# A change to a kernel

A Trainium2 kernel in raw Bass. Each change is traced through the code before it is run; then its result is given, and at the end why.

## The kernel

This version passes the check below. Parts that the changes do not touch are left out, as marked.

~~~python
from contextlib import ExitStack
import concourse.bass as bass
import numpy as np
from concourse import mybir
ALU = mybir.AluOpType
ACT = mybir.ActivationFunctionType
F32 = mybir.dt.float32
F32R = mybir.dt.float32r
AX_X = mybir.AxisListType.X
P = 128
B, NQ, DIM = 2, 64, 256
TOK = B * NQ
NCTX, CTX = 1024, 512
KT = DIM // P
CT = CTX // P
KEYT = NCTX // P
H0, DH0 = 16, 64
INNER = H0 * DH0
PAIRS = H0 // 2
HA = 4
F, E = 1024, 8
FT = F // P
H1, DH1 = 16, 16
DIN, DST, NH, HD = 512, 128, 8, 64
CONV, TAPS = DIN + 2 * DST, 4
CHT = CONV // P
PAD = NQ + TAPS - 1
POOL, SD, RETDIM = 50, 64, 16
UNIT = 2048
UNITS = (["wq", "wk0", "wk1", "wv0", "wv1", "wout", "att", "f1b"] + [f"f1e{e}" for e in range(E)]
         + ["f2b"] + [f"f2e{e}" for e in range(E)] + ["xat", "mb1", "mb2", "mb3"]
         + [f"m1e{e}" for e in range(E)] + [f"m2e{e}" for e in range(E)])
RELEASE = {u: n + 1 for n, u in enumerate(UNITS)}
NR, NA, NB, NC = 4, 5, 4, 4
CONST = {}
COLS = {}
VECS = {}
def _lay(table, items):
    at = 0
    for name, n in items:
        table[name] = (at, at + n)
        at += n
    return at
NCONST = _lay(CONST, [("ident", P), ("ones", P), ("same", P), ("causal", P), ("tie", P), ("neg", P),
                      ("hmask", 8), ("neghalf", 1), ("dec", E), ("fold", NQ), ("headof", 2)])
NCOLS = _lay(COLS, [("gate_b1", KT), ("conv_w", CHT * TAPS), ("conv_b", CHT), ("nk", 1), ("gw2", KT * E),
                    ("wr", KT * E)])
NVECS = _lay(VECS, [("ln_scale", DIM), ("ln_bias", DIM), ("ln_g", DIM), ("ln_b", DIM), ("bo", DIM),
                    ("qk_gamma", 2 * DH0), ("gate_b2", E), ("nv", DH0), ("b_proj", DIM), ("norm_w", DIM),
                    ("gnorm_w", DIN), ("dt_bias", NH), ("A_log", NH), ("D_param", NH), ("sw2", SD), ("br", E)])
BIAS1, BIAS2 = (0, F), (F, F + DIM)
NROWS = F + DIM
N_RSQRT, RSQRT_QK = 11, 4
ROWT = B * PAIRS
GROUPS = ROWT // 2
CHUNKS, CHUNK = 16, 1024
TURN = PAIRS
SPLIT_AT = {0: (4, 5), 1: (6,), 2: (7,), TURN - 1: (8, 9), TURN: (12, 13), TURN + 1: (14,), TURN + 2: (15,)}
SPLIT_AT_Q = {(b, 2 * k + 1): n for b, first in ((0, 0), (1, 10)) for k, n in enumerate(range(first, 4 + 8 * b))}
def plan_places():
    last, plan = {}, []
    def put(unit, place, after=None):
        need = RELEASE[last[place]] if place in last else 0
        if after:
            need = max(need, RELEASE[after])
        last[place] = unit
        plan.append((unit, place, need))
# ... lines 68 to 74 left out
        put(unit, place, after="wout" if n < len(cycle) and place >= NR else None)
# ... lines 76 to 80 left out
PLAN = plan_places()
PLACE = {unit: place for unit, place, _ in PLAN}
LANDED = {unit: 16 * sum(1 for _, q, _ in PLAN[:n + 1] if q == place) for n, (unit, place, _) in enumerate(PLAN)}
def bc(ap, axis, n):
    shape = list(ap.shape)
    shape.insert(axis, n)
    return ap.unsqueeze(axis).to_broadcast(shape)
def cut(base, at, *free):
    n = 1
    for f in free:
        n *= f
    ap = base[:, at:at + n]
    if len(free) == 1:
        return ap
    axes = "abcd"[:len(free)]
    return ap.rearrange(f"p ({' '.join(axes)}) -> p {' '.join(axes)}", **dict(zip(axes, free)))
ONCE = {
    "tensor_made": [
        "null_ps", "out0_ps", "qkT_ps", "simA_ps", "ptA_ps", "pvA_ps", "outA_ps", "gh_ps", "g_ps",
        "qk1_ps", "v1_ps", "o1tok_ps", "out1_ps", "xbc_ps", "dt_ps", "z_ps", "decay_ps", "G_ps",
        "xs_ps", "ym_ps", "ygT_ps", "y_tok_ps", "sc_ps", "pq_ps", "km_ps", "vm_ps", "lg_ps",
        "scT_ps", "rank_ps", "pmT_ps", "ret_ps", "retT_ps", "gate_ps", "route_ps", "maskT_ps"],
    "scalar_made": [
        "sq_ready", "qkT_sb", "simA_exp", "ptA_sb", "gT_sb", "expA", "xbc_sbA", "dte",
        "conv_tanh", "z_tanh", "dtl", "ex_ready", "gm_ready", "ygT_sb", "pq_sb", "sct", "km_sb",
        "vm_sb", "pm_exp", "pmT_sb", "retT_sb", "gate_tanh", "rz", "maskT_sb"],
    "vector_made": [
        "null_sb", "nv_ready", "qk_ready", "simA_max", "probsA", "hm_ready", "k1_sb", "o1_ready", "xbc_sbV",
        "dtn_ready", "conv_done", "dtA_ready", "xs_act", "M_ready", "yg_ready", "scz", "scb_ready",
        "cmp_ready", "lmax", "pm_ready", "ret_sb", "mask_ready", "dm_ready", "rneg", "result"],
}
def perceiver_kernel(nc, x_in, ctx_in, ctxT_in, units_in, const_in, cols_in, vecs_in, rows_in, gate_in, out):
    with ExitStack() as stack:
        def sb(name, *free):
            return stack.enter_context(nc.sbuf_tensor(name, [P, *free], F32))
        names = {}
        def ev(name):
            if name not in names:
                names[name] = stack.enter_context(nc.semaphore(name))
            return names[name]
        ticked = {kind: [] for kind in ONCE}
        def made(name):
            kind = next(k for k, results in ONCE.items() if name in results)
            return ev(kind), ONCE[kind].index(name) + 1
        def tick(name):
            kind = next(k for k, results in ONCE.items() if name in results)
            ticked[kind].append(name)
            assert ticked[kind] == ONCE[kind][:len(ticked[kind])], "ONCE is not in the program's order"
            return ev(kind), 1
        with ExitStack() as pairs:
            def pair(name, *free):
                return [pairs.enter_context(nc.sbuf_tensor(name + half, [P, *free], F32R)) for half in ("_hi", "_lo")]
            CXT = pair("ctx_turned", CT, NCTX)
            CXN = pair("ctx_split", KEYT, CTX)
            QP = pair("q_keys", CT, PAIRS, P)
            PT = pair("probs_turned", KEYT, 2 * P)
        ctxmem = sb("ctxmem", (NB + NC) * UNIT)
        ctxT = cut(ctxmem, 0, B, KT, NCTX)
        ctxN = cut(ctxmem, B * KT * NCTX, B, KEYT, DIM)
        arena = sb("arena", 8 * UNIT)
        fixed = sb("fixed", NR * UNIT)
        pbuf = sb("pbuf", 4 * 1152)
        work = sb("work", PAIRS * TOK)
# ... lines 144 to 149 left out
        xn = sb("xn", DIM)
        xT = sb("xT", KT, TOK)
        vsb = sb("vsb", DIM)
        small = sb("small", 320)
        def c_(name):
            return const[:, CONST[name][0]:CONST[name][1]]
        def p_(name):
            return cols[:, COLS[name][0]:COLS[name][1]]
        def v_(name):
            return vecs[:, VECS[name][0]:VECS[name][1]]
        def unit(name):
            n = PLACE[name]
            if n < NR:
                return fixed[:, n * UNIT:(n + 1) * UNIT]
            if n < NR + NA:
                return arena[:, (n - NR) * UNIT:(n - NR + 1) * UNIT]
            n = (n - NR - NA + NC) % (NB + NC)
            return ctxmem[:, n * UNIT:(n + 1) * UNIT]
        ident = c_("ident")
        cw = p_("conv_w").rearrange("p (t k) -> p t k", t=CHT)
        W = [stack.enter_context(nc.psum_tensor(f"W{n}", [P, 1024], F32)) for n in range(4)]
        def bank(n):
            return W[n // 2][:, 512 * (n % 2):512 * (n % 2) + 512]
# ... lines 173 to 186 left out
        z1 = cut(small, 192, B * PAIRS, 2)
        z1s, rinv1 = cut(small, 224, B * PAIRS), cut(small, 240, B * PAIRS)
        dta, dtm, dtn, dte = (cut(small, 256 + 8 * n, NH) for n in range(4))
        dt, expA, dtA, dtAn = (cut(small, 128 + 8 * n, NH) for n in range(4))
# ... lines 191 to 200 left out
        QB = [cut(work, 0, PAIRS, P), cut(pbuf, 3072, PAIRS, P)]
        NVL = cut(vsb, 0, 2, DH0)
        DW = [cut(hn, P * n, 2, NQ) for n in range(2)]
        gatew = cut(pbuf, 4096, KT, DIM)
        scr = arena[:, NA * UNIT:]
        QK, QKT, PA = cut(scr, 0, 512), cut(scr, 512, 4, TOK), cut(scr, 1024, HA, TOK)
        SA, PTA, SQ = cut(scr, 1536, HA, NQ), cut(scr, 1792, HA, TOK), cut(scr, 2304, 512)
        XE = cut(scr, 0, E, KT, TOK)
        U, UT = cut(scr, 2048, F), cut(scr, 3072, FT, TOK)
        HG, HM, GT = cut(scr, 4096, KT, TOK), cut(scr, 4352, KT, B * E), cut(scr, 4400, TOK)
        DM, MASKT, ACC = cut(scr, 4096, E * TOK), cut(scr, 5120, TOK), cut(scr, 5248, DIM)
        QZ = cut(scr, 0, 2, B, 8, NQ)
        PT1 = [cut(scr, 2048 + 1152 * n, 9, TOK) for n in range(2)]
        SELF, O1, K1 = cut(scr, 4352, B, PAIRS, NQ), cut(scr, 5376, B, PAIRS, 2, DH1), cut(scr, 5888, 2, TOK)
        probs1 = cut(pbuf, 0, 4, 1152)
        Q1 = cut(work, 0, 2, TOK)
        XP, C1 = cut(scr, 0, CHT, B, PAD), cut(scr, 832, CHT, TOK)
        XC, TH = cut(scr, 1600, CHT, TOK), cut(scr, 2368, CHT * TOK)
        ZS, ZT, XS = cut(scr, 3136, DIN), cut(scr, 3648, DIN), cut(scr, 4160, DIN)
        DTX, Y2, GM = cut(scr, 4672, DIN), cut(scr, 5184, DIN), cut(scr, 5696, TOK)
        DX = cut(scr, 0, DIN)
        EX, MT = cut(pbuf, 0, NH, TOK), cut(pbuf, 1024, NH, TOK)
        YG, YGT = cut(pbuf, 2048, DIN), cut(pbuf, 2560, 4, TOK)
        PQ, KM, VM = cut(pbuf, 3072, 2, TOK), cut(pbuf, 3328, TOK), cut(pbuf, 3456, DIM)
        SCB, SCT, CMP, CMP2, KEEP, KEEPS = (cut(pbuf, 3712 + P * n, P) for n in range(6))
        LG, PEN, PM, PMT = (cut(work, P * n, P) for n in range(4))
        RET, RETT = cut(work, 512, DIM), cut(work, 768, KT, TOK)
# ... lines 228 to 233 left out
        def bank67(kind, n):
            return bank(6 + uses67.index((kind, n)) % 2)
        def qp_bank(b, j):
            ps = bank(j % 4) if b == 0 else bank67("ql_sb", PAIRS + j)
            return ps.rearrange("p (c m) -> p c m", c=CT)
        def chunk_of(n, part):
            k = n % 4
            return CXT[part][:, k, :] if n % 8 < 4 else CXN[part][:, 2 * k:2 * k + 2, :]
        def stage_of(n):
            return stage[n % 2] if n % 8 < 4 else stage[n % 2].rearrange("p (t c) -> p t c", t=2)
        def f32(ap):
            return ap.bitcast(F32)
# ... lines 246 to 250 left out
            def load(n):
                name, place, used = PLAN[n]
                if used:
                    sync.wait_ge(ev("units_used"), used)
                sync.dma_start(unit(name), units_in[UNITS.index(name)]).then_inc(ev(f"place{place}"), 16)
# ... lines 256 to 274 left out
            def load_chunk(n):
                b, k = n // 8, n % 4
                if n >= 2:
                    pool.wait_ge(ev("ctx_lo"), n - 1)
                if n % 8 < 4:
                    pool.dma_start(stage[n % 2], ctxT_in[b, k * P:(k + 1) * P]).then_inc(ev(f"chunk{n % 2}"), 16)
                else:
                    pool.dma_start(stage[n % 2].rearrange("p (t c) -> p t c", t=2),
                                   ctx_in[b, 2 * k * P:2 * (k + 1) * P].rearrange("(t p) c -> p t c", p=P))\
                        .then_inc(ev(f"chunk{n % 2}"), 16)
# ... lines 285 to 289 left out
                pool.tensor_tensor(dst, src, c_("neghalf").to_broadcast([P, wide]), ALU.pow)\
# ... lines 291 to 309 left out
        def _(act):
            turned = [0]
            def keep_xT(ps):
                turned[0] += 1
                act.wait_ge(ev("xT_ps"), turned[0])
                act.copy(xT[:, :, :], ps[:, 0:DIM].rearrange("p (k t) -> p k t", k=KT)).then_inc(ev("xT_sb"), 1)
            def hidden(n, func):
                for hf in range(2):
                    act.wait_ge(ev("pre_ps"), 2 * n + hf + 1)
                    act.activation(U[:, hf * 512:(hf + 1) * 512], bank(4 + hf), func).then_inc(ev("u_ready"), 1)
# ... lines 320 to 325 left out
            def keep_hi(n):
                act.wait_ge(ev(f"chunk{n % 2}"), 16 * (n // 2 + 1))
                if n == 8:
                    act.wait_ge(ev("sim_done"), TURN)
                if n == 12:
                    act.wait_ge(ev("op_ps"), CT * GROUPS // 2)
                act.copy(chunk_of(n, 0), stage_of(n)).then_inc(ev("ctx_hi"), 1)
            def keep_q_hi(b):
                if b:
                    act.wait_ge(ev("sim_done"), TURN)
                for j in range(PAIRS):
                    act.wait_ge(ev("qp_ps"), b * PAIRS + j + 1)
                    act.copy(QP[0][:, :, j, :], qp_bank(b, j)).then_inc(ev("qh_sb"), 1)
                    if (b, j) in SPLIT_AT_Q:
                        keep_hi(SPLIT_AT_Q[b, j])
            def keep_probs_hi(r):
                for c in range(2):
                    act.wait_ge(ev("pt_ps"), 2 * r + c + 1)
                    act.copy(PT[0][:, 4 * c:4 * c + 4, (r % 2) * P:(r % 2 + 1) * P],
                             bank(4 + c).rearrange("p (t m) -> p t m", t=4)).then_inc(ev("ph_sb"), 1)
            def keep_op(g):
                for c in range(CT):
                    act.wait_ge(ev("op_ps"), CT * g + c + 1)
                    if g >= 2 and c == 0:
                        act.wait_ge(ev("oT_ps"), g - 1)
                    act.copy(op[g % 2][:, c], bank67("op_sb", CT * g + c)[:, 0:2 * P].rearrange("p (h q) -> p h q", h=4))\
                        .then_inc(ev("op_sb"), 1)
            def softmax0(r):
                for n in SPLIT_AT.get(r, ()):
                    keep_hi(n)
                act.wait_ge(ev("negm_ready"), r + 1)
                if r >= 2:
                    act.wait_ge(ev("pt_ps"), 2 * (r - 1))
                act.activation(probs0[:, r % 2, :], W[r % 2][:, :], ACT.Exp, bias=negm[:, r:r + 1],
                               accum_out=stat[:, r, 1:2]).then_inc(ev("exp_done"), 1)
                act.activation(stat[:, r, 0:1], null_s[:, r:r + 1], ACT.Exp, bias=negm[:, r:r + 1])\
                    .then_inc(ev("p0_done"), 1)
                act.wait_ge(ev("rinv_ready"), r + 1)
                act.mul(probs0[:, r % 2, :], probs0[:, r % 2, :], rinv0[:, r:r + 1]).then_inc(ev("probs_ready"), 1)
# ... lines 365 to 381 left out
            act.wait_ge(ev("qkv_ps"), 1)
            act.activation(SQ, bank(2), ACT.Square).then_inc(*tick("sq_ready"))
            act.wait_ge(ev("qkv_ps"), 2)
            act.copy(vsb[:, :], bank(3)[:, 0:DIM]).then_inc(ev("v_sb"), 1)
            act.wait_ge(*made("qkT_ps"))
            act.copy(QKT, bank(4).rearrange("p (t m) -> p t m", t=4)).then_inc(*tick("qkT_sb"))
            act.wait_ge(*made("simA_max"))
            act.activation(SA, SA, ACT.Exp, scale=DH0 ** -0.5).then_inc(*tick("simA_exp"))
            act.wait_ge(*made("ptA_ps"))
            act.copy(PTA, bank(7).rearrange("p (t m) -> p t m", t=4)).then_inc(*tick("ptA_sb"))
            keep_xT(bank(1))
            keep_xT(bank(0))
# ... lines 394 to 398 left out
            act.wait_ge(ev("gT_ps"), 1)
            act.copy(GT[0:E + 1, :], bank(3)[0:E + 1, 0:TOK]).then_inc(*tick("gT_sb"))
            hidden(0, ACT.Gelu_apprx_tanh)
            keep_xT(bank(4))
            act.wait_ge(*made("v1_ps"))
            act.copy(vsb[:, :], bank(6)[:, 0:DIM]).then_inc(ev("v_sb"), 1)
            act.wait_ge(ev("self_ps"), 1)
            act.copy(SELF[:, 0], bank(4).rearrange("p (j q) -> p j q", j=PAIRS)).then_inc(ev("self_sb"), 1)
            act.wait_ge(ev("pads_zero"), 4)
            for r in range(ROWT + 2):
                if r >= 2:
                    q = r - 2
                    for n, (t, bk) in enumerate(((0, 4), (6, 7))):
                        act.wait_ge(ev("pt1_ps"), 3 * q + (1, 3)[n])
                        if q >= 2:
                            act.wait_ge(ev("pv1_ps"), q - 1)
                        act.copy(PT1[q % 2][:, t:t + 3, :], bank(bk)[:, 0:3 * P].rearrange("p (t m) -> p t m", t=3))\
                            .then_inc(ev("pt1_sbA"), 1)
                if r < ROWT:
# ... lines 418 to 420 left out
                    if r >= 4:
                        act.wait_ge(ev("pt1_ps"), 3 * (r - 3))
                    act.activation(probs1[:, r % 4, 0:NCTX], W[r % 2][:, :], ACT.Exp, bias=negm[:, m:m + 1],
                                   accum_out=z1[:, m, 0:1]).then_inc(ev("exp1_ctx"), 1)
                    act.activation(probs1[:, r % 4, NCTX + NQ * b:NCTX + NQ * (b + 1)], SELF[:, b, j, :], ACT.Exp,
                                   bias=negm[:, m:m + 1], accum_out=z1[:, m, 1:2]).then_inc(ev("exp1_done"), 1)
            keep_xT(bank(4))
            act.activation(expA, v_("A_log"), ACT.Exp).then_inc(*tick("expA"))
            keep_xT(bank(0))
            act.wait_ge(*made("xbc_ps"))
            act.copy(XP[:, 4:6, :, TAPS - 1:], bank(3)[:, 0:2 * TOK].rearrange("p (t b q) -> p t b q", t=2, b=B))\
                .then_inc(*tick("xbc_sbA"))
            act.wait_ge(*made("xbc_sbA"))
            act.wait_ge(*made("xbc_sbV"))
            for t in range(CHT):
                act.activation(C1[:, t, :].rearrange("p (b q) -> p b q", b=B), XP[:, t, :, TAPS - 1:], ACT.Identity,
                               bias=p_("conv_b")[:, t:t + 1], scale=cw[:, t, TAPS - 1:TAPS]).then_inc(ev("tap3"), 1)
            act.wait_ge(*made("dtn_ready"))
            act.activation(dte, dtn, ACT.Exp).then_inc(*tick("dte"))
            act.wait_ge(*made("conv_done"))
            act.activation(TH, C1.rearrange("p t m -> p (t m)"), ACT.Tanh, scale=0.5).then_inc(*tick("conv_tanh"))
            act.wait_ge(*made("z_ps"))
            act.activation(ZT, bank(4), ACT.Tanh, scale=0.5).then_inc(*tick("z_tanh"))
            act.wait_ge(*made("dte"))
            act.activation(dte, dte, ACT.Ln, bias=1.0).then_inc(*tick("dtl"))
            act.wait_ge(*made("decay_ps"))
            act.activation(EX, W[1][:, :].rearrange("p (h t) -> p h t", h=NH), ACT.Exp).then_inc(*tick("ex_ready"))
            act.wait_ge(*made("G_ps"))
            act.mul(GM, bank(6)[:, 0:TOK], 0.25).then_inc(*tick("gm_ready"))
            act.wait_ge(*made("ygT_ps"))
            act.copy(YGT, bank(0).rearrange("p (t m) -> p t m", t=4)).then_inc(*tick("ygT_sb"))
            keep_xT(bank(0))
            act.wait_ge(*made("pq_ps"))
            act.copy(PQ[0:SD], bank(2)[0:SD, 0:2 * TOK].rearrange("p (n t) -> p n t", n=2)).then_inc(*tick("pq_sb"))
            act.wait_ge(*made("scz"))
            act.activation(sct, scz, ACT.Tanh, scale=0.5).then_inc(*tick("sct"))
            act.wait_ge(*made("km_ps"))
            act.copy(KM[0:SD, :], bank(3)[0:SD, 0:TOK]).then_inc(*tick("km_sb"))
            act.wait_ge(*made("vm_ps"))
            act.copy(VM, bank(4)[:, 0:DIM]).then_inc(*tick("vm_sb"))
            act.wait_ge(*made("lmax"))
            act.activation(PM, LG, ACT.Exp, bias=lmax, accum_out=zsum).then_inc(*tick("pm_exp"))
            act.wait_ge(*made("pmT_ps"))
            act.copy(PMT, bank(0)[:, 0:P]).then_inc(*tick("pmT_sb"))
            act.wait_ge(*made("retT_ps"))
            act.copy(RETT, bank(3)[:, 0:DIM].rearrange("p (k t) -> p k t", k=KT)).then_inc(*tick("retT_sb"))
            act.wait_ge(*made("gate_ps"))
            act.activation(GTH, bank(6)[:, 0:DIM], ACT.Tanh, scale=0.5).then_inc(*tick("gate_tanh"))
# ... lines 469 to 479 left out
        def _(dve):
            steps, asked, given = [0], [0], [0]
            def step(ins):
                steps[0] += 1
                ins.then_inc(ev("vector_step"), 1)
                dve.wait_ge(ev("vector_step"), steps[0])
            def rsqrt(ins):
                asked[0] += 1
                ins.then_inc(ev("var_ready"), 1)
                dve.wait_ge(ev("rstd_ready"), asked[0])
            def norm(src, dst, eps):
                step(dve.bn_stats(st6, src))
                step(dve.bn_aggr(mv, st6))
                rsqrt(dve.tensor_scalar(ve, mv[:, 1:2], eps, None, ALU.add))
                return dve.tensor_scalar(dst, src, mv[:, 0:1], rstd, ALU.subtract, ALU.mult)
            def give(ins):
                given[0] += 1
                ins.then_inc(ev("xn_ready"), 1)
            def use_hidden(n):
                for hf in range(2):
                    dve.wait_ge(ev("uT_ps"), 2 * n + hf + 1)
                    dve.tensor_copy(UT[:, 4 * hf:4 * hf + 4, :], bank(6 + hf).rearrange("p (t m) -> p t m", t=4))\
                        .then_inc(ev("uT_sb"), 1)
# ... lines 503 to 512 left out
            def keep_lo(n):
                dve.wait_ge(ev("ctx_hi"), n + 1)
                dve.tensor_tensor(chunk_of(n, 1), stage_of(n), f32(chunk_of(n, 0)), ALU.subtract)\
                    .then_inc(ev("ctx_lo"), 1)
            def keep_q_lo(b):
                for j in range(PAIRS):
                    dve.wait_ge(ev("qh_sb"), b * PAIRS + j + 1)
                    dve.tensor_tensor(QP[1][:, :, j, :], qp_bank(b, j), f32(QP[0][:, :, j, :]), ALU.subtract)\
                        .then_inc(ev("ql_sb"), 1)
                    if (b, j) in SPLIT_AT_Q:
                        keep_lo(SPLIT_AT_Q[b, j])
            def keep_probs_lo(r):
                for c in range(2):
                    dve.wait_ge(ev("ph_sb"), 2 * r + c + 1)
                    at = (slice(None), slice(4 * c, 4 * c + 4), slice((r % 2) * P, (r % 2 + 1) * P))
                    dve.tensor_tensor(PT[1][at], bank(4 + c).rearrange("p (t m) -> p t m", t=4), f32(PT[0][at]),
                                      ALU.subtract).then_inc(ev("pl_sb"), 1)
            def keep_heads(g):
                dve.wait_ge(ev("oT_ps"), g + 1)
                b, j = g // (GROUPS // B), 2 * (g % (GROUPS // B))
                dve.tensor_copy(oT0[:, j:j + 2, b * NQ:(b + 1) * NQ],
                                bank67("oT_sb", g)[:, 0:P].rearrange("p (j q) -> p j q", j=2)).then_inc(ev("oT_sb"), 1)
            def softmax0(r):
                dve.wait_ge(ev("sim_done"), r + 1)
                step(dve.tensor_reduce(mx[:, r % 2:r % 2 + 1], W[r % 2][:, :], AX_X, ALU.max))
                dve.tensor_scalar(negm[:, r:r + 1], mx[:, r % 2:r % 2 + 1], null_s[:, r:r + 1], -1.0, ALU.max, ALU.mult)\
                    .then_inc(ev("negm_ready"), 1)
                for n in SPLIT_AT.get(r, ()):
                    keep_lo(n)
                dve.wait_ge(ev("p0_done"), r + 1)
                z = zs[:, r % 2:r % 2 + 1]
                step(dve.tensor_tensor(z, stat[:, r, 0:1], stat[:, r, 1:2], ALU.add))
                dve.reciprocal(rinv0[:, r:r + 1], z).then_inc(ev("rinv_ready"), 1)
            def null_probs(g):
                dve.wait_ge(ev("rinv_ready"), 2 * g + 2)
                step(dve.tensor_tensor(w_null[:, 2 * g:2 * g + 2], stat[:, 2 * g:2 * g + 2, 0], rinv0[:, 2 * g:2 * g + 2],
                                       ALU.mult))
                if g >= 2:
                    dve.wait_ge(ev("oT_ps"), g - 1)
                dve.tensor_tensor(DW[g % 2], bc(c_("fold"), 1, 2), bc(w_null[:, 2 * g:2 * g + 2], 2, NQ), ALU.mult)\
                    .then_inc(ev("dw_ready"), 1)
            keep_q_lo(0)
            dve.wait_ge(*made("null_ps"))
            dve.tensor_copy(null_s, bank(5)[:, 0:ROWT]).then_inc(*tick("null_sb"))
# ... lines 557 to 603 left out
            dve.tensor_tensor(SA, SA, bc(smax, 2, NQ), ALU.subtract).then_inc(*tick("simA_max"))
# ... lines 605 to 608 left out
            for b in range(B):
                lo, hi = b * NQ, (b + 1) * NQ
                ins = dve.tensor_tensor(PA[lo:hi, :, lo:hi], SA[lo:hi], bc(srec[lo:hi], 2, NQ), ALU.mult)
            ins.then_inc(*tick("probsA"))
            dve.wait_ge(*made("pvA_ps"))
            give(dve.tensor_copy(xn[:, :], bank(0)[:, 0:DIM]))
# ... lines 615 to 620 left out
            dve.tensor_tensor(HM.rearrange("p k (b e) -> p k b e", b=B),
                              bc(p_("gw2").rearrange("p (k e) -> p k e", k=KT), 2, B), bc(hmean, 3, E), ALU.mult)\
                .then_inc(*tick("hm_ready"))
            dve.wait_ge(*made("g_ps"))
            step(dve.scalar_tensor_tensor(out=gmix, in0=bank(2)[:, 0:B * E].rearrange("p (b e) -> p b e", b=B),
                                          scalar=1.0 / NQ, in1=bc(v_("gate_b2"), 1, B), op0=ALU.mult, op1=ALU.add))
            dve.tensor_copy(gtok[0:NQ, 0:E], gmix[0:NQ, 0, :]).then_inc(ev("gtok_ready"), 1)
            dve.tensor_copy(gtok[NQ:P, 0:E], gmix[NQ:P, 1, :]).then_inc(ev("gtok_ready"), 1)
            dve.tensor_copy(gtok[:, E:E + 1], c_("ones")[:, 0:1]).then_inc(ev("gtok_ready"), 1)
            for e in range(E):
                dve.tensor_tensor(XE[:, e].rearrange("p k (b s) -> p k b s", b=B),
                                  xT[:, :, :].rearrange("p k (b s) -> p k b s", b=B),
                                  bc(bc(gmix[:, :, e], 1, KT), 3, NQ), ALU.mult).then_inc(ev("xe_ready"), 1)
            use_hidden(0)
            for n in range(E + 1):
# ... lines 636 to 643 left out
            step(dve.tensor_tensor(x[:, :], x[:, :], v_("b_proj"), ALU.add))
            dve.wait_ge(*made("qk1_ps"))
            step(dve.tensor_copy(Q1, bank(5)[:, 0:2 * TOK].rearrange("p (i t) -> p i t", i=2)))
            dve.tensor_copy(K1, bank(5)[:, 2 * TOK:].rearrange("p (i t) -> p i t", i=2)).then_inc(*tick("k1_sb"))
            for i in range(2):
                for b in range(B):
                    dve.tensor_tensor(QZ[:, i, b], bc(Q1[:, i, b * NQ:(b + 1) * NQ], 1, 8), bc(c_("hmask"), 2, NQ),
                                      ALU.mult).then_inc(ev("qz_ready"), 1)
            dve.wait_ge(ev("self_ps"), 2)
            dve.tensor_copy(SELF[:, 1], bank(7).rearrange("p (j q) -> p j q", j=PAIRS)).then_inc(ev("self_sb"), 1)
            dve.wait_ge(ev("self_sb"), 2)
            step(dve.tensor_reduce(selfmax, SELF.rearrange("p b j q -> p (b j) q"), AX_X, ALU.max))
            for r in range(ROWT + 2):
                if r < ROWT:
                    m = (r % 2) * PAIRS + r // 2
                    dve.wait_ge(ev("sim1_done"), r + 1)
                    step(dve.tensor_reduce(mx[:, r % 2:r % 2 + 1], W[r % 2][:, :], AX_X, ALU.max))
                    dve.tensor_scalar(negm[:, m:m + 1], mx[:, r % 2:r % 2 + 1], selfmax[:, m:m + 1], -1.0, ALU.max, ALU.mult)\
                        .then_inc(ev("negm1_ready"), 1)
                if r >= 2:
                    q = r - 2
                    dve.wait_ge(ev("pt1_ps"), 3 * q + 2)
                    if q >= 2:
                        dve.wait_ge(ev("pv1_ps"), q - 1)
                    dve.tensor_copy(PT1[q % 2][:, 3:6, :], bank(5)[:, 0:3 * P].rearrange("p (t m) -> p t m", t=3))\
                        .then_inc(ev("pt1_sbV"), 1)
            dve.wait_ge(ev("exp1_done"), ROWT)
            step(dve.tensor_tensor(z1s, z1[:, :, 0], z1[:, :, 1], ALU.add))
            step(dve.reciprocal(rinv1, z1s))
            dve.wait_ge(ev("pv1_ps"), ROWT)
            dve.tensor_tensor(O1.rearrange("p b j h d -> p (b j) (h d)"), bank(6).rearrange("p (m n) -> p m n", m=ROWT),
                              bc(rinv1, 2, 2 * DH1), ALU.mult).then_inc(*tick("o1_ready"))
            dve.wait_ge(*made("o1tok_ps"))
            give(dve.tensor_copy(xn[:, :], bank(0)[:, 0:DIM]))
            dve.wait_ge(*made("out1_ps"))
            step(dve.tensor_tensor(x[:, :], bank(1)[:, 0:DIM], x[:, :], ALU.add))
            step(norm(x[:, :], hn[:, :], 1e-5))
            step(dve.tensor_tensor_reduce(out=xn[:, :], in0=hn[:, :], in1=hn[:, :], scale=1.0, scalar=0.0,
                                          op0=ALU.mult, op1=ALU.add, accum_out=ms))
            rsqrt(dve.tensor_scalar(ve, ms, 1.0 / DIM, 1e-5, ALU.mult, ALU.add))
            give(dve.scalar_tensor_tensor(out=xn[:, :], in0=hn[:, :], scalar=rstd, in1=v_("norm_w"), op0=ALU.mult,
                                          op1=ALU.mult))
            step(dve.tensor_tensor(x[:, :], x[:, :], hn[:, :], ALU.add))
            dve.wait_ge(*made("xbc_ps"))
            dve.wait_ge(ev("xp_zero"), 1)
            dve.tensor_copy(XP[:, 0:4, :, TAPS - 1:], bank(2).rearrange("p (t b q) -> p t b q", t=4, b=B))\
                .then_inc(*tick("xbc_sbV"))
            dve.wait_ge(*made("dt_ps"))
            step(dve.tensor_tensor(dta, bank(5)[:, 0:NH], v_("dt_bias"), ALU.add))
            step(dve.tensor_scalar(dneg, dta, -1.0, None, ALU.mult))
            dve.tensor_tensor(dtn, dta, dneg, ALU.min).then_inc(*tick("dtn_ready"))
            step(dve.tensor_scalar(dtm, dta, 0.0, None, ALU.max))
            dve.wait_ge(*made("xbc_sbA"))
            for k in range(TAPS - 1):
                for t in range(CHT):
# ... lines 699 to 708 left out
            step(dve.tensor_tensor(dtAn, dt, expA, ALU.mult))
            dve.tensor_scalar(dtA, dtAn, -1.0, None, ALU.mult).then_inc(*tick("dtA_ready"))
            dve.wait_ge(*made("conv_tanh"))
            dve.scalar_tensor_tensor(out=XC.rearrange("p t m -> p (t m)"), in0=TH, scalar=1.0,
# ... lines 713 to 777 left out
            step(dve.scalar_tensor_tensor(out=req, in0=rl, scalar=rmax, in1=c_("dec"), op0=ALU.is_equal, op1=ALU.mult))
# ... lines 779 to 803 left out
        def _(pe):
            turned = [0]
            def need(u):
                pe.wait_ge(ev(f"place{PLACE[u]}"), LANDED[u])
            def turn_x(dst, src, let_go=False):
                turned[0] += 1
                pe.wait_ge(ev("xn_ready"), turned[0])
                mm = pe.transpose(dst[:, 0:P], src[:, 0:P], ident)
                if let_go:
                    mm.then_inc(ev("units_used"), 1)
                pe.transpose(dst[:, P:2 * P], src[:, P:2 * P], ident).then_inc(ev("xT_ps"), 1)
                pe.wait_ge(ev("xT_sb"), turned[0])
# ... lines 816 to 856 left out
            def turn_probs(r):
                pe.wait_ge(ev("probs_ready"), r + 1)
                for c in range(2):
                    if r == 0:
                        pe.wait_ge(*made("null_sb"))
                    else:
                        pe.wait_ge(ev("pl_sb"), 2 * r - 1 + c)
                    for t in range(4):
                        mm = pe.transpose(bank(4 + c)[:, t * P:(t + 1) * P],
                                          probs0[:, r % 2, (4 * c + t) * P:(4 * c + t + 1) * P], ident)
                    mm.then_inc(ev("pt_ps"), 1)
            def free67(kind, n):
                at = uses67.index((kind, n))
                if at >= 2:
                    before, m = uses67[at - 2]
                    pe.wait_ge(ev(before), m + 1)
                return bank67(kind, n)
# ... lines 874 to 934 left out
            def project_out(pairs):
                for j in pairs:
                    mm = pe.matmul(bank(0)[:, 0:DIM], oT0[:, j, :], wo[:, j, :], start=(j == 0), stop=(j == PAIRS - 1))
                    if j == PAIRS - 2:
                        mm.then_inc(ev("units_used"), 1)
                return mm
# ... lines 941 to 986 left out
            def layer1(u, lhs, start):
                w = unit(u).rearrange("p (k n) -> p k n", k=KT)
                need(u)
                for hf in range(2):
                    for k in range(KT):
                        mm = pe.matmul(bank(4 + hf), lhs(k), w[:, k, hf * 512:(hf + 1) * 512],
                                       start=start and k == 0, stop=False)
                mm.then_inc(ev("units_used"), 1)
# ... lines 995 to 1007 left out
            def finish_layer1(lhs, n):
                for hf in range(2):
                    pe.matmul(bank(4 + hf), lhs, bias_rows[0:n, 512 * hf:512 * (hf + 1)], start=False, stop=True)\
                        .then_inc(ev("pre_ps"), 1)
            def turn_hidden(n):
                for hf in range(2):
                    pe.wait_ge(ev("u_ready"), 2 * n + hf + 1)
                    for t in range(4):
                        mm = pe.transpose(bank(6 + hf)[:, t * P:(t + 1) * P],
                                          U[:, (4 * hf + t) * P:(4 * hf + t + 1) * P], ident)
                    mm.then_inc(ev("uT_ps"), 1)
            def layer2(u, n):
                w = unit(u).rearrange("p (t n) -> p t n", t=FT)
                need(u)
                if n % (E + 1) >= 4:
                    pe.wait_ge(ev("y_used"), n - 3)
                for t in range(FT):
                    mm = pe.matmul(bank(n % (E + 1) % 4)[:, 0:DIM], UT[:, t, :], w[:, t, :], start=(t == 0),
                                   stop=(t == FT - 1 and u != "f2b"))
                    if t == 0 and u[:3] == "f2e" and u != "f2e0":
                        mm.then_inc(ev("units_used"), 1)
                return mm
# ... lines 1030 to 1041 left out
            for i in range(4):
                for k in range(KT):
                    mm = pe.matmul(bank(5)[:, i * P:(i + 1) * P], wx[:, k, i * P:(i + 1) * P], xT[:, k, :],
                                   start=(k == 0), stop=(k == KT - 1))
            mm.then_inc(*tick("qk1_ps"))
            for k in range(KT):
                mm = pe.matmul(bank(6)[:, 0:DIM], xT[:, k, :], wx[:, k, 512:768], start=(k == 0), stop=(k == KT - 1))
            mm.then_inc(*tick("v1_ps"))
            pe.wait_ge(*made("k1_sb"))
            pe.wait_ge(ev("qz_ready"), 4)
            pe.wait_ge(ev("v_sb"), 2)
# ... lines 1053 to 1059 left out
            def sim1(r):
                b, j = r % 2, r // 2
                i, jj = j // 4, j % 4
                if r >= 2:
                    pe.wait_ge(ev("exp1_done"), r - 1)
                for kh in range(2):
                    mm = pe.matmul(W[r % 2][:, kh * 512:(kh + 1) * 512],
                                   QZ[:, i, b, 2 * jj:2 * jj + 2, :].rearrange("p h q -> p (h q)"),
                                   ctxT[:, b, i, kh * 512:(kh + 1) * 512], start=True, stop=True)
                mm.then_inc(ev("sim1_done"), 1)
            def turn1(r):
                pe.wait_ge(ev("exp1_done"), r + 1)
                for c in range(3):
                    if r >= 1:
                        pe.wait_ge(ev("pt1_sb" + "AVA"[c]), (2 * r if c != 1 else r))
                    elif c == 0:
                        pe.wait_ge(ev("self_sb"), 2)
                    for t in range(3):
                        mm = pe.transpose(bank((4, 5, 7)[c])[:, t * P:(t + 1) * P],
                                          probs1[:, r % 4, (3 * c + t) * P:(3 * c + t + 1) * P], ident)
                    mm.then_inc(ev("pt1_ps"), 1)
            def attend1(r):
                b, j = r % 2, r // 2
                pe.wait_ge(ev("pt1_sbA"), 2 * (r + 1))
                pe.wait_ge(ev("pt1_sbV"), r + 1)
                for t in range(9):
                    rhs = ctxN[:, b, t, 32 * j:32 * j + 32] if t < 8 else vsb[:, 32 * j:32 * j + 32]
                    mm = pe.matmul(bank(6)[:, (b * PAIRS + j) * 32:(b * PAIRS + j + 1) * 32], PT1[r % 2][:, t, :], rhs,
                                   start=(t == 0), stop=(t == 8))
                mm.then_inc(ev("pv1_ps"), 1)
            pe.wait_ge(ev("ctxT_in"), 16 * B)
            pe.wait_ge(ev("ctxN_in"), 16 * B)
            for r in range(ROWT + 3):
                if r < ROWT:
                    sim1(r)
                if 2 <= r < ROWT + 2:
                    turn1(r - 2)
                if r >= 3:
                    attend1(r - 3)
            pe.wait_ge(*made("o1_ready"))
            for hh in range(2):
                for b in range(B):
                    mm = pe.matmul(bank(0)[b * NQ:(b + 1) * NQ, 0:DIM].rearrange("p (j h d) -> p h j d", j=PAIRS, h=2)[:, hh],
                                   ident[:, hh * NQ:(hh + 1) * NQ], O1[:, b, :, hh, :], start=True, stop=True)
            mm.then_inc(*tick("o1tok_ps"))
            turn_x(bank(4), xn)
            for k in range(KT):
                mm = pe.matmul(bank(1)[:, 0:DIM], xT[:, k, :], wp[:, k, :], start=(k == 0), stop=(k == KT - 1))
            mm.then_inc(*tick("out1_ps"))
            turn_x(bank(0), xn, let_go=True)
            need("mb1")
            wx = unit("mb1")[:, 0:KT * CONV].rearrange("p (k n) -> p k n", k=KT)
            wd = unit("mb1")[:, KT * CONV:KT * (CONV + NH)].rearrange("p (k n) -> p k n", k=KT)
            need("mb2")
# ... lines 1114 to 1117 left out
            for t in range(CHT):
                for k in range(KT):
                    mm = pe.matmul(W[1][:, t * P:(t + 1) * P], wx[:, k, t * P:(t + 1) * P], xT[:, k, :],
                                   start=(k == 0), stop=(k == KT - 1))
            mm.then_inc(*tick("xbc_ps"))
            for k in range(KT):
                mm = pe.matmul(bank(5)[:, 0:NH], xT[:, k, :], wd[:, k, :], start=(k == 0), stop=(k == KT - 1))
            mm.then_inc(*tick("dt_ps"))
            for k in range(KT):
                mm = pe.matmul(bank(4), xT[:, k, :], wz[:, k, :], start=(k == 0), stop=(k == KT - 1))
                if k == 0:
                    mm.then_inc(ev("units_used"), 1)
            mm.then_inc(*tick("z_ps"))
            pe.wait_ge(*made("dtA_ready"))
            for h in range(NH):
                bk = bank(2 + h // 4)
                if h == 0:
                    pe.wait_ge(*made("xbc_sbA"))
                    pe.wait_ge(*made("xbc_sbV"))
                if h % 4 == 0:
                    pe.matmul(bk, ident, bc(c_("neg"), 1, 4), start=True, stop=False, skip_group_check=True)
                ps = bk[:, (h % 4) * P:(h % 4 + 1) * P]
                pe.matmul(ps, dtA[:, h:h + 1].to_broadcast([P, P]), c_("causal"), start=False, stop=False, skip_group_check=True)
                mm = pe.matmul(ps, c_("causal"), dtAn[:, h:h + 1].to_broadcast([P, P]), start=False, stop=(h % 4 == 3), skip_group_check=True)
            mm.then_inc(*tick("decay_ps"))
            pe.wait_ge(*made("xs_act"))
            pe.matmul(bank(6)[:, 0:P], XC[:, 4, :], XC[:, 5, :], start=True, stop=True).then_inc(*tick("G_ps"))
            for t in range(4):
                mm = pe.transpose(bank(1)[:, t * P:(t + 1) * P], XC[:, t, :], ident)
# ... lines 1147 to 1225 left out
def _unit(*parts):
    flat = []
    for a, rows in parts:
        tiles = a.shape[0] // rows
        a = a.reshape(tiles, rows, a.shape[1]).transpose(1, 0, 2).reshape(rows, -1)
        flat.append(a if rows == P else np.concatenate([a, np.zeros((P - rows, a.shape[1]), a.dtype)]))
    a = np.concatenate(flat, axis=1)
    return np.concatenate([a, np.zeros((P, UNIT - a.shape[1]), a.dtype)], axis=1)
def _columns(a):
    return a.reshape(a.shape[0] // P, P, -1).transpose(1, 0, 2).reshape(P, -1)
# ... lines 1236 to 1254 left out
def _lay_constants():
    t = np.arange(P)
    same = (t[:, None] // NQ == t[None, :] // NQ)
    causal = same & (t[:, None] <= t[None, :])
    c = {"ident": np.eye(P), "ones": np.ones((P, P)), "same": same, "causal": causal,
         "tie": same & (t[:, None] < t[None, :]), "neg": np.where(causal, 0.0, -1e30),
         "hmask": np.where(t[:, None] // DH1 == np.arange(8)[None, :], DH1 ** -0.5, 0.0),
         "neghalf": np.full((P, 1), -0.5), "dec": np.tile(np.arange(E, 0, -1), (P, 1)),
         "fold": t[:, None] % NQ == np.arange(NQ)[None, :], "headof": t[:, None] // DH0 == np.arange(2)[None, :]}
    return np.concatenate([np.asarray(c[name], np.float32) for name in CONST], axis=1)
def kernel(**inputs):
    import concourse.bacc as bacc
    from concourse.bass_utils import run_bass_kernel_spmd as run
    i = {name: np.asarray(a) for name, a in inputs.items()}
    nk = i["L0_xattn_null_kv"][0][:, None]
    c = {"gate_b1": _columns(i["L0_ffn_gate_b1"]), "conv_w": _columns(i["L1_attn_conv_w"]),
         "conv_b": _columns(i["L1_attn_conv_b"]), "nk": np.concatenate([nk, nk]),
         "gw2": _columns(i["L0_ffn_gate_w2"].T), "wr": _columns(i["L1_ffn_Wr"])}
    v = {"ln_scale": i["L0_xattn_ln_scale"], "ln_bias": i["L0_xattn_ln_bias"], "ln_g": i["L0_attn_ln_g"],
         "ln_b": i["L0_attn_ln_b"], "bo": i["L0_attn_bo"],
         "qk_gamma": np.concatenate([i["L0_attn_q_gamma"], i["L0_attn_k_gamma"]]), "gate_b2": i["L0_ffn_gate_b2"],
         "nv": i["L0_xattn_null_kv"][1], "b_proj": i["L1_xattn_b_proj"], "norm_w": i["L1_attn_norm_w"],
         "gnorm_w": i["L1_attn_gnorm_w"], "dt_bias": i["L1_attn_dt_bias"], "A_log": i["L1_attn_A_log"],
         "D_param": i["L1_attn_D_param"], "sw2": i["L1_attn_scorer_w2"][0], "br": i["L1_ffn_br"]}
    biases = np.concatenate([
        np.concatenate([i["L0_ffn_Tb1"], i["L0_ffn_b1"][None]]), i["L1_ffn_b1"]])
    biases2 = np.concatenate([np.concatenate([i["L0_ffn_Tb2"], i["L0_ffn_b2"][None]]), i["L1_ffn_b2"]])
    arrays = {
        "x": i["x"].reshape(TOK, DIM),
        "ctx": i["ctx_2048"],
        "ctxT": i["ctx_2048"].transpose(0, 2, 1),
        "units": _lay_units(i),
        "constants": _lay_constants(),
        "columns": np.concatenate([c[name] for name in COLS], axis=1),
        "vectors": np.concatenate([v[name] for name in VECS]),
        "bias_rows_in": np.concatenate([biases, biases2], axis=1),
        "gate_w1": _columns(i["L0_ffn_gate_w1"].T).reshape(P, KT, DIM),
    }
    arrays = {name + "_dram": np.ascontiguousarray(a) for name, a in arrays.items()}
    nc = bacc.Bacc("TRN2", target_bir_lowering=False, num_devices=1)
    args = [nc.dram_tensor(name, a.shape, mybir.dt.from_np(a.dtype), kind="ExternalInput").ap()
            for name, a in arrays.items()]
    result = nc.dram_tensor("result_dram", (TOK, DIM), F32, kind="ExternalOutput").ap()
    perceiver_kernel(nc, *args, result)
    r = run(nc, [arrays], core_ids=[0])
    return r.results[0]["result_dram"].reshape(B, NQ, DIM)
~~~

## The check

Each version is built for the chip and then run in the instruction-level simulator with its race detector on. The run must end, and the outputs must be finite and agree with the reference within bounds. A version can fail by a data race, a semaphore race, a deadlock, NaN or inf, wrong values, a read of memory that it has not written, or a refusal by the build. The simulator fills memory that was never written with NaN and refuses most reads of bytes that still belong to an earlier tile.

## Change 1, to the kernel above

~~~diff
--- before.py
+++ after.py
@@ -31,7 +31,7 @@
          + ["f2b"] + [f"f2e{e}" for e in range(E)] + ["xat", "mb1", "mb2", "mb3"]
          + [f"m1e{e}" for e in range(E)] + [f"m2e{e}" for e in range(E)])
 RELEASE = {u: n + 1 for n, u in enumerate(UNITS)}
-NR, NA, NB, NC = 4, 5, 4, 4
+NR, NA, NB, NC = 4, 5, 3, 4
 CONST = {}
 COLS = {}
 VECS = {}
@@ -42,7 +42,8 @@
         at += n
     return at
 NCONST = _lay(CONST, [("ident", P), ("ones", P), ("same", P), ("causal", P), ("tie", P), ("neg", P),
-                      ("hmask", 8), ("neghalf", 1), ("dec", E), ("fold", NQ), ("headof", 2)])
+                      ("hmask", 8), ("neghalf", 1), ("dec", E), ("fold", NQ), ("headof", 2), ("sum4", 2 * 32),
+                      ("ownhead", 32)])
 NCOLS = _lay(COLS, [("gate_b1", KT), ("conv_w", CHT * TAPS), ("conv_b", CHT), ("nk", 1), ("gw2", KT * E),
                     ("wr", KT * E)])
 NVECS = _lay(VECS, [("ln_scale", DIM), ("ln_bias", DIM), ("ln_g", DIM), ("ln_b", DIM), ("bo", DIM),
@@ -97,15 +98,15 @@
 ONCE = {
     "tensor_made": [
         "null_ps", "out0_ps", "qkT_ps", "simA_ps", "ptA_ps", "pvA_ps", "outA_ps", "gh_ps", "g_ps",
-        "qk1_ps", "v1_ps", "o1tok_ps", "out1_ps", "xbc_ps", "dt_ps", "z_ps", "decay_ps", "G_ps",
+        "qk1_ps", "v1_ps", "rb_ps", "o1T_ps", "out1_ps", "xbc_ps", "dt_ps", "z_ps", "decay_ps", "G_ps",
         "xs_ps", "ym_ps", "ygT_ps", "y_tok_ps", "sc_ps", "pq_ps", "km_ps", "vm_ps", "lg_ps",
         "scT_ps", "rank_ps", "pmT_ps", "ret_ps", "retT_ps", "gate_ps", "route_ps", "maskT_ps"],
     "scalar_made": [
-        "sq_ready", "qkT_sb", "simA_exp", "ptA_sb", "gT_sb", "expA", "xbc_sbA", "dte",
+        "sq_ready", "qkT_sb", "simA_exp", "ptA_sb", "gT_sb", "rb_sb", "expA", "xbc_sbA", "dte",
         "conv_tanh", "z_tanh", "dtl", "ex_ready", "gm_ready", "ygT_sb", "pq_sb", "sct", "km_sb",
         "vm_sb", "pm_exp", "pmT_sb", "retT_sb", "gate_tanh", "rz", "maskT_sb"],
     "vector_made": [
-        "null_sb", "nv_ready", "qk_ready", "simA_max", "probsA", "hm_ready", "k1_sb", "o1_ready", "xbc_sbV",
+        "null_sb", "nv_ready", "qk_ready", "simA_max", "probsA", "hm_ready", "k1_sb", "rsel_ready", "o1_ready", "xbc_sbV",
         "dtn_ready", "conv_done", "dtA_ready", "xs_act", "M_ready", "yg_ready", "scz", "scb_ready",
         "cmp_ready", "lmax", "pm_ready", "ret_sb", "mask_ready", "dm_ready", "rneg", "result"],
 }
@@ -134,7 +135,7 @@
             CXN = pair("ctx_split", KEYT, CTX)
             QP = pair("q_keys", CT, PAIRS, P)
             PT = pair("probs_turned", KEYT, 2 * P)
-        ctxmem = sb("ctxmem", (NB + NC) * UNIT)
+        ctxmem = sb("ctxmem", 8 * UNIT)
         ctxT = cut(ctxmem, 0, B, KT, NCTX)
         ctxN = cut(ctxmem, B * KT * NCTX, B, KEYT, DIM)
         arena = sb("arena", 8 * UNIT)
@@ -211,9 +212,11 @@
         DM, MASKT, ACC = cut(scr, 4096, E * TOK), cut(scr, 5120, TOK), cut(scr, 5248, DIM)
         QZ = cut(scr, 0, 2, B, 8, NQ)
         PT1 = [cut(scr, 2048 + 1152 * n, 9, TOK) for n in range(2)]
-        SELF, O1, K1 = cut(scr, 4352, B, PAIRS, NQ), cut(scr, 5376, B, PAIRS, 2, DH1), cut(scr, 5888, 2, TOK)
+        SELF, K1 = cut(scr, 4352, B, PAIRS, NQ), cut(scr, 5888, 2, TOK)
+        Q1 = cut(scr, 5376, 2, TOK)
+        PV = cut(ctxmem, (NB + NC) * UNIT, ROWT, P)
+        RSEL, RB, OT1 = cut(work, 0, ROWT, 32), cut(work, 512, KT, TOK), cut(work, 768, KT, TOK)
         probs1 = cut(pbuf, 0, 4, 1152)
-        Q1 = cut(work, 0, 2, TOK)
         XP, C1 = cut(scr, 0, CHT, B, PAD), cut(scr, 832, CHT, TOK)
         XC, TH = cut(scr, 1600, CHT, TOK), cut(scr, 2368, CHT * TOK)
         ZS, ZT, XS = cut(scr, 3136, DIN), cut(scr, 3648, DIN), cut(scr, 4160, DIN)
@@ -424,7 +427,8 @@
                                    accum_out=z1[:, m, 0:1]).then_inc(ev("exp1_ctx"), 1)
                     act.activation(probs1[:, r % 4, NCTX + NQ * b:NCTX + NQ * (b + 1)], SELF[:, b, j, :], ACT.Exp,
                                    bias=negm[:, m:m + 1], accum_out=z1[:, m, 1:2]).then_inc(ev("exp1_done"), 1)
-            keep_xT(bank(4))
+            act.wait_ge(*made("rb_ps"))
+            act.copy(RB, bank(1)[:, 0:DIM].rearrange("p (i t) -> p i t", i=KT)).then_inc(*tick("rb_sb"))
             act.activation(expA, v_("A_log"), ACT.Exp).then_inc(*tick("expA"))
             keep_xT(bank(0))
             act.wait_ge(*made("xbc_ps"))
@@ -653,30 +657,36 @@
             dve.tensor_copy(SELF[:, 1], bank(7).rearrange("p (j q) -> p j q", j=PAIRS)).then_inc(ev("self_sb"), 1)
             dve.wait_ge(ev("self_sb"), 2)
             step(dve.tensor_reduce(selfmax, SELF.rearrange("p b j q -> p (b j) q"), AX_X, ALU.max))
-            for r in range(ROWT + 2):
+            for r in range(ROWT + 4):
+                if r >= 7 and r % 4 == 3:
+                    dve.wait_ge(ev("pv1_ps"), r - 3)
+                    dve.tensor_copy(PV[:, r - 7:r - 3, :], bank(6).rearrange("p (r m) -> p r m", r=4))\
+                        .then_inc(ev("pv1_sb"), 1)
                 if r < ROWT:
                     m = (r % 2) * PAIRS + r // 2
                     dve.wait_ge(ev("sim1_done"), r + 1)
                     step(dve.tensor_reduce(mx[:, r % 2:r % 2 + 1], W[r % 2][:, :], AX_X, ALU.max))
                     dve.tensor_scalar(negm[:, m:m + 1], mx[:, r % 2:r % 2 + 1], selfmax[:, m:m + 1], -1.0, ALU.max, ALU.mult)\
                         .then_inc(ev("negm1_ready"), 1)
-                if r >= 2:
+                if 2 <= r < ROWT + 2:
                     q = r - 2
                     dve.wait_ge(ev("pt1_ps"), 3 * q + 2)
                     if q >= 2:
                         dve.wait_ge(ev("pv1_ps"), q - 1)
                     dve.tensor_copy(PT1[q % 2][:, 3:6, :], bank(5)[:, 0:3 * P].rearrange("p (t m) -> p t m", t=3))\
                         .then_inc(ev("pt1_sbV"), 1)
-            dve.wait_ge(ev("exp1_done"), ROWT)
-            step(dve.tensor_tensor(z1s, z1[:, :, 0], z1[:, :, 1], ALU.add))
-            step(dve.reciprocal(rinv1, z1s))
-            dve.wait_ge(ev("pv1_ps"), ROWT)
-            dve.tensor_tensor(O1.rearrange("p b j h d -> p (b j) (h d)"), bank(6).rearrange("p (m n) -> p m n", m=ROWT),
-                              bc(rinv1, 2, 2 * DH1), ALU.mult).then_inc(*tick("o1_ready"))
-            dve.wait_ge(*made("o1tok_ps"))
-            give(dve.tensor_copy(xn[:, :], bank(0)[:, 0:DIM]))
+                if r == ROWT:
+                    dve.wait_ge(ev("exp1_done"), ROWT)
+                    step(dve.tensor_tensor(z1s, z1[:, :, 0], z1[:, :, 1], ALU.add))
+                    step(dve.reciprocal(rinv1, z1s))
+                    dve.tensor_tensor(RSEL, bc(rinv1, 2, 32), bc(c_("ownhead"), 1, ROWT), ALU.mult)\
+                        .then_inc(*tick("rsel_ready"))
+            dve.wait_ge(*made("rb_sb"))
+            dve.wait_ge(*made("o1T_ps"))
+            dve.tensor_tensor(OT1, bank(0)[:, 0:DIM].rearrange("p (i t) -> p i t", i=KT), RB, ALU.mult)\
+                .then_inc(*tick("o1_ready"))
             dve.wait_ge(*made("out1_ps"))
-            step(dve.tensor_tensor(x[:, :], bank(1)[:, 0:DIM], x[:, :], ALU.add))
+            step(dve.tensor_tensor(x[:, :], bank(2)[:, 0:DIM], x[:, :], ALU.add))
             step(norm(x[:, :], hn[:, :], 1e-5))
             step(dve.tensor_tensor_reduce(out=xn[:, :], in0=hn[:, :], in1=hn[:, :], scale=1.0, scalar=0.0,
                                           op0=ALU.mult, op1=ALU.add, accum_out=ms))
@@ -1082,10 +1092,13 @@
                 b, j = r % 2, r // 2
                 pe.wait_ge(ev("pt1_sbA"), 2 * (r + 1))
                 pe.wait_ge(ev("pt1_sbV"), r + 1)
+                if r >= 4 and r % 4 == 0:
+                    pe.wait_ge(ev("pv1_sb"), r // 4)
                 for t in range(9):
-                    rhs = ctxN[:, b, t, 32 * j:32 * j + 32] if t < 8 else vsb[:, 32 * j:32 * j + 32]
-                    mm = pe.matmul(bank(6)[:, (b * PAIRS + j) * 32:(b * PAIRS + j + 1) * 32], PT1[r % 2][:, t, :], rhs,
-                                   start=(t == 0), stop=(t == 8))
+                    v = ctxN[:, b, t, 32 * j:32 * j + 32] if t < 8 else vsb[:, 32 * j:32 * j + 32]
+                    at = 32 * (t % 4)
+                    mm = pe.matmul(bank(6)[at:at + 32, (r % 4) * P:(r % 4 + 1) * P], v, PT1[r % 2][:, t, :],
+                                   start=(t < 4), stop=(t > 4))
                 mm.then_inc(ev("pv1_ps"), 1)
             pe.wait_ge(ev("ctxT_in"), 16 * B)
             pe.wait_ge(ev("ctxN_in"), 16 * B)
@@ -1096,15 +1109,25 @@
                     turn1(r - 2)
                 if r >= 3:
                     attend1(r - 3)
+            pe.wait_ge(*made("rsel_ready"))
+            blocks = [(i, b) for i in range(KT) for b in range(B)]
+            for n, (i, b) in enumerate(blocks):
+                for jj in range(4):
+                    mm = pe.matmul(bank(1)[32 * jj:32 * jj + 32, n * NQ:(n + 1) * NQ], RSEL[:, b * PAIRS + 4 * i + jj, :],
+                                   c_("fold"), start=True, stop=True)
+            mm.then_inc(*tick("rb_ps"))
+            pe.wait_ge(ev("pv1_sb"), ROWT // 4)
+            sum4 = c_("sum4").rearrange("p (h m) -> p h m", h=2)
+            for n, (i, b) in enumerate(blocks):
+                for hh in range(2):
+                    for jj in range(4):
+                        mm = pe.matmul(bank(0)[32 * jj:32 * jj + 32, n * NQ:(n + 1) * NQ], sum4[:, hh, :],
+                                       PV[:, 2 * (4 * i + jj) + b, hh * NQ:(hh + 1) * NQ],
+                                       start=(hh == 0), stop=(hh == 1))
+            mm.then_inc(*tick("o1T_ps"))
             pe.wait_ge(*made("o1_ready"))
-            for hh in range(2):
-                for b in range(B):
-                    mm = pe.matmul(bank(0)[b * NQ:(b + 1) * NQ, 0:DIM].rearrange("p (j h d) -> p h j d", j=PAIRS, h=2)[:, hh],
-                                   ident[:, hh * NQ:(hh + 1) * NQ], O1[:, b, :, hh, :], start=True, stop=True)
-            mm.then_inc(*tick("o1tok_ps"))
-            turn_x(bank(4), xn)
             for k in range(KT):
-                mm = pe.matmul(bank(1)[:, 0:DIM], xT[:, k, :], wp[:, k, :], start=(k == 0), stop=(k == KT - 1))
+                mm = pe.matmul(bank(2)[:, 0:DIM], OT1[:, k, :], wp[:, k, :], start=(k == 0), stop=(k == KT - 1))
             mm.then_inc(*tick("out1_ps"))
             turn_x(bank(0), xn, let_go=True)
             need("mb1")
@@ -1260,7 +1283,9 @@
          "tie": same & (t[:, None] < t[None, :]), "neg": np.where(causal, 0.0, -1e30),
          "hmask": np.where(t[:, None] // DH1 == np.arange(8)[None, :], DH1 ** -0.5, 0.0),
          "neghalf": np.full((P, 1), -0.5), "dec": np.tile(np.arange(E, 0, -1), (P, 1)),
-         "fold": t[:, None] % NQ == np.arange(NQ)[None, :], "headof": t[:, None] // DH0 == np.arange(2)[None, :]}
+         "fold": t[:, None] % NQ == np.arange(NQ)[None, :], "headof": t[:, None] // DH0 == np.arange(2)[None, :],
+         "sum4": np.concatenate([(t[:, None] % 32 == np.arange(32)) & (np.arange(32) // DH1 == hh) for hh in range(2)], 1),
+         "ownhead": t[:, None] // NQ == np.arange(32)[None, :] // DH1}
     return np.concatenate([np.asarray(c[name], np.float32) for name in CONST], axis=1)
 def kernel(**inputs):
     import concourse.bacc as bacc
~~~

### Trace

1. Hunks in order.
- `NB` 4→3: place numbering in `unit` and `plan_places`.
- `CONST` gains `sum4` (64 columns) and `ownhead` (32).
- `ONCE`: `o1tok_ps` replaced by `rb_ps`, `o1T_ps`; `rb_sb` and `rsel_ready` added.
- `ctxmem` fixed at `8 * UNIT`.
- `O1` removed, `Q1` moved to `scr` 5376; new `PV` in `ctxmem`; `RSEL`, `RB`, `OT1` in `work`.
- ACT: `keep_xT(bank(4))` replaced by a copy of bank 1 to `RB`.
- DVE: loop of 20 trips, bank 6 → `PV` (`pv1_sb`), `RSEL`, `OT1` from bank 0, residual from bank 2; one `give` removed.
- `attend1`: operands swapped, outputs per quadrant of bank 6.
- PE tail: new matmuls into banks 1 and 0, projection into bank 2; one `turn_x` removed.
- Host constants.

2. Does a weight unit land on `PV`? `PV` starts at 7·2048 and holds 16·128 = 2048 floats, ending at the end of `ctxmem`. `(n - NR - NA + NC) % 7` sends places 9, 10, 11 to slots 4, 5, 6 and places 12–15 to slots 0–3. Slot 7 is never returned. `ctxT` and `ctxN` fill floats 0–8192. `PV` overlays the freed `CXN` pair, last read by layer-0 matmuls that precede `pv1_ps` on PE. The body of `plan_places` is left out, so the load order with one place fewer is not traced.

3. Space. Printed floats: `ctxmem` 16384, `arena` 16384, `fixed` 8192, `pbuf` 4608, `work` 1024, `xn`/`xT`/`vsb` 768, `small` 320: 47680. The allocations of lines 144–149 are left out; the layout tables give `NCONST` 947 (was 851), `NCOLS` 65, `NVECS` 2600, `NROWS` 1280, and `x`, `hn` 512: 5404. Total 53084 floats = 212,336 bytes. The Trainium skill, "SBUF — State Buffer", gives about 208 KiB usable, 212,992 bytes. The 384 new bytes fit with about 500 to spare before padding.

4. Views. `Q1` is `scr` 5376–5632, between `SELF` (ends 5376) and `K1` (5888). DVE writes it under `step` before `QZ` reads it. It overlaps `ACC` (5248–5504), whose users are left out. `RSEL` 0–512, `RB` 512–768 and `OT1` 768–1024 fill `work` exactly; each is written whole before its first read, behind `rsel_ready`, `rb_sb`, `o1_ready`.

5. Accumulation in `attend1`. t = 0–3 start in partitions 0, 32, 64, 96; t = 4 adds in quadrant 0; t = 5, 6, 7 add and stop; t = 8 adds and stops in quadrant 0. Does one start clear another group's bits? The Trainium skill, "PSUM — Partial Sum Buffer", says a start clears bits over the bank only in the quadrants written, and leaves the data. Its warning concerns two open groups in one quadrant; here row r's four groups are closed before row r+1 starts. Finished columns survive until copied. The bank 0 loop has the same form: hh = 0 starts four quadrants, hh = 1 finishes them, then n advances.

6. Operands. Stationary `v` is [128, 32], moving `PT1[..][:, t, :]` is [128, 128], output [32, 128]. `RSEL[:, m, :]` [128, 32] with `fold` [128, 64], and `sum4[:, hh, :]` with a 64-column `PV` slice, give [32, 64]. Outputs at partition 96 are new. The Trainium skill, "TensorE: Matmul & The Clock Gate", lists 0/32/64/96 as tile positions taken from the output's start partition, and measures 4×4 packing. All use the full 128 rows, so no second row tile shares a bank. The `OT1` product has one PSUM input, and `RSEL`'s two SBUF inputs both start at partition 0.

7. Bank 6 handover. DVE r = 7 waits `pv1_ps` ≥ 4 and copies rows 0–3; `attend1(4)` waits `pv1_sb` ≥ 1. Likewise r = 11: 8, then `attend1(8)` waits 2; r = 15: 12, then `attend1(12)` waits 3; r = 19: 16, rows 12–15, `pv1_sb` = 4 = `ROWT // 4`. PE is off the bank during every copy, and all 128 × 512 elements are written before each.

8. Deadlock? DVE r = 7 needs `attend1(3)`, issued at PE r = 6 after `sim1(6)` (`exp1_done` 5) and `turn1(4)` (`pt1_sbA` 8, `pt1_sbV` 4). `pt1_sbV` 4 comes at DVE r = 5; the fifth exp needs the maximum from DVE r = 4. All lie before r = 7. At r = 15, `attend1(11)` and `turn1(12)` need `pt1_sbV` 12 from DVE r = 13. At r = 16 the `exp1_done` 16 wait needs the r = 15 maximum, already issued; q = 15 follows at r = 17 and feeds `attend1(15)`. ACT waits `rb_ps` after its loop has given `pt1_sbA` 32. PE then waits `pv1_sb` 4, which depends on `pv1_ps` only. No cycle appears.

9. Banks 0, 1, 2. These are `W[0]` and half of `W[1]`, last read by the exps and the DVE maxima. PE waits `rsel_ready`, which follows `wait_ge(exp1_done, ROWT)` and the stepped reduces. ACT reads bank 1 while PE writes bank 0, a different bank. Bank 2 is written after `o1_ready`, read after `out1_ps`, and rewritten by the `xbc` matmuls after `turn_x`'s `xn_ready` wait, given after the stepped residual add. That wait also orders the transposes into bank 0 after the `OT1` read. Bank 1's later transposes follow `o1_ready`, hence `rb_sb`.

10. Removed block. One `give`, one `turn_x`, one `keep_xT` leave together, so `xn_ready`, `xT_ps`, `xT_sb` stay aligned. `expA` now issues after `rb_ps` rather than after `xT_ps`; every exp and `negm` update is finished by then, and the rest of `small`'s map is left out. DVE neighbours: `RSEL` reads `rinv1` after a `step`; `OT1` shares no bytes with the last `PV` copy. Tick order is `k1_sb`, `rsel_ready`, `o1_ready`; `v1_ps`, `rb_ps`, `o1T_ps`, `out1_ps`; `gT_sb`, `rb_sb`, `expA`, as `ONCE` lists.

11. Values. `PV[32u + c, r, 64h + q]` is quadrant u's partial sum for value column c. `sum4[p, hh, m]` is 1 where p % 32 = m and m // 16 = hh, so it sums the four quadrants and keeps head hh's columns. Row index `2 * (4 * i + jj) + b` = 2j + b matches `b, j = r % 2, r // 2`. `RB[32jj + c, i, 64b + q]` = `rinv1[64(c // 16) + q, 8b + j]`, matching `m`. Column n·64 = 128i + 64b, and feature 128i + 32jj + c = 32j + 16h + d, the old `(j h d)` order that `wp[:, k, :]` expects.

12. Weighing. No printed line yields a fault. Open risks, first met first: a build refusal over the thin space margin or the partition-96 outputs, then the untraced plan with `NB` = 3. The riskiest new access is DVE's read of bank 6 between PE groups, closed by `pe.wait_ge(ev("pv1_sb"), r // 4)` and `dve.wait_ge(ev("pv1_ps"), r - 3)`. The version is expected to pass.

Verdict before the run: it passes the check (chance of passing: 62 in 100).

### Result

The version passed the check.

## Why change 1 passed

A near version failed with a data race:

~~~text
PsumBankConflict: PSUM bank conflict (core 0): DVE READ(W3) and the earlier PE WRITE(W3) both use PSUM bank 6, partitions 0-31, and nothing orders them: the earlier instruction is PE instruction #1759 and engine DVE is only synchronized with PE instructions through #1747.
Prior Instruction I-3592 :  PE Matmult out=[dt.float32@W3_set+128:[[1024, 32], [1, 128]]] in=[dt.float32@arena_set+14464:[[16384, 128], [1, 128]], dt.float32@vsb_set:[[256, 128], [1, 32]]] start_tensor_calc=False stop_tensor_calc=True tile_size=(128, 32) tile_position=(0, 0)  update:S[pv1_ps]++1
[cut]
~~~

From that version to this one (the hunks that bear on the fault; 2 others are left out):

~~~diff
--- before.py
+++ after.py
@@ -659,4 +659,8 @@
             step(dve.tensor_reduce(selfmax, SELF.rearrange("p b j q -> p (b j) q"), AX_X, ALU.max))
             for r in range(ROWT + 4):
+                if r >= 7 and r % 4 == 3:
+                    dve.wait_ge(ev("pv1_ps"), r - 3)
+                    dve.tensor_copy(PV[:, r - 7:r - 3, :], bank(6).rearrange("p (r m) -> p r m", r=4))\
+                        .then_inc(ev("pv1_sb"), 1)
                 if r < ROWT:
                     m = (r % 2) * PAIRS + r // 2
@@ -672,9 +676,4 @@
                     dve.tensor_copy(PT1[q % 2][:, 3:6, :], bank(5)[:, 0:3 * P].rearrange("p (t m) -> p t m", t=3))\
                         .then_inc(ev("pt1_sbV"), 1)
-                if r >= 4:
-                    q = r - 4
-                    dve.wait_ge(ev("pv1_ps"), q + 1)
-                    dve.tensor_copy(PV[:, (q % 2) * PAIRS + q // 2, :], bank(6)[:, (q % 4) * P:(q % 4 + 1) * P])\
-                        .then_inc(ev("pv1_sb"), 1)
                 if r == ROWT:
                     dve.wait_ge(ev("exp1_done"), ROWT)
@@ -1094,6 +1093,6 @@
                 pe.wait_ge(ev("pt1_sbA"), 2 * (r + 1))
                 pe.wait_ge(ev("pt1_sbV"), r + 1)
-                if r >= 4:
-                    pe.wait_ge(ev("pv1_sb"), r - 3)
+                if r >= 4 and r % 4 == 0:
+                    pe.wait_ge(ev("pv1_sb"), r // 4)
                 for t in range(9):
                     v = ctxN[:, b, t, 32 * j:32 * j + 32] if t < 8 else vsb[:, 32 * j:32 * j + 32]
~~~

The change puts four rows' outputs in one PSUM bank: `attend1(r)` writes `bank(6)[at:at + 32, (r % 4) * P:(r % 4 + 1) * P]`, and VectorE must copy them to `PV`. The deciding rule is in the Trainium skill, "PSUM — Partial Sum Buffer": two engines in one bank and quadrant collide even at disjoint columns. The message names the same unit: bank 6, partitions 0-31.

The near version guarded by column slot. VectorE copied row q after `pv1_ps` ≥ q + 1, and rows 1 to 3 waited on no `pv1_sb`. The message's matmul reads `vsb_set` at column 0 and writes `W3_set+128`, so it is t = 8 of row 1. It is 12 instructions past #1747, which fits the last 3 transposes of `turn1(2)` plus the 9 matmuls of `attend1(1)`. That makes #1747 the transpose that raises `pt1_ps` to 8, the count VectorE waits for at r = 4. This matmul raises `pv1_ps` to 2 and every copy from row 1 on waits for at least 2, so the unordered read is the copy of row 0, which waited for 1.

This version hands over the whole bank. `dve.wait_ge(ev("pv1_ps"), r - 3)` at r = 7, 11, 15, 19 waits for 4, 8, 12, 16 rows. `pe.wait_ge(ev("pv1_sb"), r // 4)` then holds rows 4, 8 and 12 until copies 1, 2 and 3 finish. The fourth copy is followed by `pe.wait_ge(ev("pv1_sb"), ROWT // 4)`. No chip run is shown: not run.

The trace in hindsight. Step 7 decided it: the copies at r = 7, 11, 15, 19 against the waits of rows 4, 8, 12 keep TensorE off bank 6. Step 3 rested on left-out lines: it inferred the allocations from `NCONST`, `NCOLS`, `NVECS`, `NROWS` and assumed sizes for `x` and `hn`, so its margin of about 500 bytes is a guess, though the sums recount. Steps 2, 4 and 10 left `plan_places`, the users of `ACC` and part of `small` untraced. The pass settles that the build accepts the space and the partition-96 outputs, and that the plan with `NB` = 3 runs clean in the simulator.

To carry over. When several matmul groups share one PSUM bank at different columns and another engine copies them out, check that the waits hand over the bank and quadrant in both directions; a wait per column slot leaves the next group's writes unordered with the copy.
